# A change to a kernel

A Trainium2 kernel in raw Bass. Each change is traced through the code before it is run; then its result is given, and at the end why.

## The inputs

From the reference program:

~~~python
kernel_name = 'mk_macaron_d1_jaxref_r8_1f7a91'
~~~

The reference program's inputs, by name, type and shape:

~~~text
L0_attn_x: float32 [1, 2048, 128]
L0_attn_in_proj_w: float32 [128, 288]
L0_attn_conv_w: float32 [4, 1, 288]
L0_attn_conv_b: float32 [288]
L0_attn_theta: float32 [1, 1, 32, 4, 4]
L0_attn_decay_slopes: float32 [28]
L0_attn_anchor_slopes: float32 [4]
L0_attn_score_scale: float32 [32]
L0_attn_deriv_logits: float32 [3]
L0_attn_norm_scale: float32 [32]
L0_attn_W_re: float32 [16, 4]
L0_attn_W_im: float32 [16, 4]
L0_attn_out_proj_w: float32 [128, 128]
L0_ffn_gate_w: float32 [8, 128]
L0_ffn_gate_b: float32 [8]
L0_ffn_w1: float32 [8, 512, 128]
L0_ffn_b1: float32 [8, 512]
L0_ffn_w2: float32 [8, 128, 512]
L0_ffn_b2: float32 [8, 128]
~~~

## The kernel

This version passes the check below. Parts that the changes do not touch are left out, as marked.

~~~python
from contextlib import ExitStack
import numpy as np
import concourse.bass as bass
from concourse import mybir
F32 = mybir.dt.float32
BF16 = mybir.dt.bfloat16
I32 = mybir.dt.int32
ALU = mybir.AluOpType
ACT = mybir.ActivationFunctionType
AX = mybir.AxisListType
P = 128
L = 2048
D = 128
NT = L // P
GT = 4
NG = NT // GT
CH = GT * P
E = 8
HID = 512
HC = HID // P
NBLK = NT + E - 1
RING = 6
LEAD = 3
TURNS = (NBLK - LEAD) // RING
TAIL = LEAD + TURNS * RING
K = 32
H = D // K
M = 4
ACT_M = (M, M, M, M)
A = 4
CK = 4
PAD = CK - 1
TOTAL = 2 * D + K
V_TILES = (3, 2, 3, 2)
EPS = 1e-5
ROUND = 12582912.0
ROUND_POS = 8388608.0
TWO_PI = float(np.nextafter(np.float32(2 * np.pi), np.float32(0)))
RSQRT_SEED = float(0x5F3759DF)
S_DIV = 1.0 / (2.0 * H * M)
class Steps:
    def __init__(self, engine, semaphore):
        self.engine, self.semaphore, self.count = engine, semaphore, 0
    def did(self, instruction):
        self.count += 1
        instruction.then_inc(self.semaphore, 1)
    def wait(self):
        self.engine.wait_ge(self.semaphore, self.count)
    def then(self, instruction):
        self.did(instruction)
        self.wait()
def build(nc, x, gate_w, gate_b, w1, b1, w2, b2, in_w, conv_w, conv_b, theta, score_par, deriv,
          norm_scale, w_reim, out_w, out):
    with ExitStack() as ctx:
        def sb(name, shape, dt=F32):
            return ctx.enter_context(nc.sbuf_tensor(name, shape, dt))
        def pb(name, shape=(P, 512), dt=F32):
            return ctx.enter_context(nc.psum_tensor(name, list(shape), dt))
        def sem(name):
            return ctx.enter_context(nc.semaphore(name))
        pairs = nc.dram_tensor("pairs", (L, 2 * D), F32, kind="Internal").ap()
        x1_rows = nc.dram_tensor("x1_rows", (L, D), F32, kind="Internal").ap()
        pairs_v = pairs.rearrange("(n p) (i d) -> p n i d", p=P, i=2)
        w1_sb = sb("w1_sb", [P, E, HID])
        w2_sb = sb("w2_sb", [P, E, HC, D])
        b1_sb = sb("b1_sb", [P, E, HC])
        b2_sb = sb("b2_sb", [P, E, D])
        gw_sb = sb("gw_sb", [P, K])
        gb_sb = sb("gb_sb", [P, E])
        inw_sb = sb("inw_sb", [P, TOTAL])
        cw_sb = sb("cw_sb", [P, CK, 2 * D])
        cbv_sb = sb("cbv_sb", [P, 2])
        th_sb = sb("th_sb", [P, M])
        sp_sb = sb("sp_sb", [P, CK + 3])
        dl_sb = sb("dl_sb", [P, 3])
        dmix = sb("dmix", [P, 8])
        ns_sb = sb("ns_sb", [P, 2, M])
        wri_sb = sb("wri_sb", [P, 2, M, H])
        wbd_sb = sb("wbd_sb", [P, 2 * M, K, H])
        ow_sb = sb("ow_sb", [P, D])
        ident = sb("ident", [P, P])
        head_mask = sb("head_mask", [P, K])
        fold = sb("fold", [P, K])
        before = sb("before", [P, P], BF16)
        ones_b = sb("ones_b", [P, P], BF16)
        first_tile = sb("first_tile", [P, E, NT])
        rev_e = sb("rev_e", [P, E])
        ones_e = sb("ones_e", [P, E])
        blk_no = sb("blk_no", [P, NBLK])
        tok_no = sb("tok_no", [P, 1])
        tile_no = sb("tile_no", [P, NT])
        slot_no = sb("slot_no", [P, P, NT], BF16)
        no_tok = sb("no_tok", [P, NBLK])
        half_pi = sb("half_pi", [P, 1])
        round_c = sb("round_c", [P, 1])
        expand = sb("expand", [P, P])
        tw = sb("tw", [P, CH])
        anchor = sb("anchor", [P, 4])
        head_i = sb("head_i", [P, 1], I32)
        xr = sb("xr", [P, NT, D])
        xn = sb("xn", [P, NT, D])
        rows = sb("rows", [P, RING, 2, D])
        res = sb("res", [P, NBLK, D])
        st = sb("st", [P, NT, 6])
        ln = sb("ln", [P, 8, NT])
        lg = sb("lg", [P, E, NT])
        oh = sb("oh", [P, E, NT], BF16)
        rt = sb("rt", [P, 2, E, NT])
        re8 = sb("re8", [P, 4, E])
        mx = sb("mx", [P, NT])
        slot_b = sb("slot_b", [P, NT])
        slot_s = sb("slot_s", [P, NT], BF16)
        inv = sb("inv", [P, 2, NBLK])
        tok_i = sb("tok_i", [P, NBLK], I32)
        cmp_b = sb("cmp_b", [1, NBLK, E])
        exp_f = sb("exp_f", [1, NBLK])
        exp_i = sb("exp_i", [1, NBLK], I32)
        xT = sb("xT", [P, PAD + L])
        xsT = sb("xsT", [P, 2, P])
        w1_now = sb("w1_now", [P, 2, HID])
        hT = sb("hT", [P, 2, HID])
        zs = sb("zs", [P, PAD + CH])
        sx = sb("sx", [P, CH])
        pw = sx
        val = sb("val", [P, 2, CH])
        gate = sb("gate", [P, NG, CH])
        in_blk = val[:, :, :].rearrange("p i n -> p (i n)").bitcast(BF16)[:, 0:NT * 3 * NBLK].rearrange(
            "p (n i b) -> p n i b", i=3, b=NBLK)
        ub = sb("ub", [P, M, CH])
        vb = sb("vb", [P, M, CH])
        sn = res[:, 0:NT, :].rearrange("p n d -> p (n d)").rearrange("p (m t) -> p m t", m=M)
        cs = sb("cs", [P, 2, M, CH])
        pos = hT[:, 0, :]
        ga = sb("ga", [P, 2, CH])
        g_sb = w1_now[:, 1, :]
        den = sb("den", [P, CH])
        earlier = sb("earlier", [P, P])
        ygt = hT[:, 1, :]
        imb = sb("imb", [P, M, CH])
        num = sb("num", [P, 2 * M, CH])
        carry = sb("carry", [P, 2 * M, 1])
        sq = sb("sq", [P, 2 * M, CH])
        nw = sb("nw", [P, 3, P + 2 * GT])
        rs = rows[:, 0:2, :, :].rearrange("p r i (k h) -> p (r i) k h", h=H)
        ln1 = sb("ln1", [P, 5])
        p_t = pb("p_t")
        p_m = pb("p_m")
        p_a = pb("p_a")
        p_b = pb("p_b")
        p_c = pb("p_c")
        p_d = pb("p_d")
        p_y = pb("p_y")
        p_x = pb("p_x")
        in_slot = w1_now[:, :, :].rearrange("p i n -> p (i n)").bitcast(BF16).rearrange("p (s n) -> p s n", n=NT)
        INV = p_c[:, 0:2 * NBLK].rearrange("p (i b) -> p i b", b=NBLK)
        p_h = (p_a, p_b)
        p_xs, p_ys = (p_x, p_t), (p_y, p_m)
        p_hd = (p_y, p_x)
        p_rs = (p_d, p_d, p_d, p_c)
        squares_of = lambda c: (ub, vb) if c == NG - 1 else (sq[:, 0:M, :], sq[:, M:2 * M, :])
        p_turned = lambda q: (p_t, p_d, p_c, p_b)[q % NG] if q < 2 * NG or q == 3 * NG - 1 else p_t
        LOG = p_a[:, 0:P].rearrange("p (n e) -> p n e", e=E)
        RANK = p_m[:, P:2 * P].rearrange("p (e n) -> p e n", e=E)
        TOT = p_m[:, 2 * P:3 * P].rearrange("p (e n) -> p e n", e=E)
        BEFORE = p_m[:, 0:1]
        SQS = p_m[:, 3 * P:4 * P]
        s_x = [sem(f"s_x{g}") for g in range(NG)]
        s_gate = sem("s_gate")
        s_small = sem("s_small")
        s_w1 = sem("s_w1")
        s_w2 = sem("s_w2")
        s_b = sem("s_b")
        s_pairs = sem("s_pairs")
        s_x1 = [sem(f"s_x1{g}") for g in range(NG)]
        s_rows = [sem(f"s_rows{i}") for i in range(RING)]
        s_scat = sem("s_scat")
        ones_ready = sem("ones_ready")
        const_ready = sem("const_ready")
        pos_ready = sem("pos_ready")
        wz_ready = sem("wz_ready")
        wri_ready = sem("wri_ready")
        wbd_ready = sem("wbd_ready")
        th_ready = sem("th_ready")
        pre_dve = sem("pre_dve")
        pre_act = sem("pre_act")
        xn_ready = sem("xn_ready")
        xna_ready = sem("xna_ready")
        rstd_ready = sem("rstd_ready")
        xt_done = sem("xt_done")
        xT_ready = sem("xT_ready")
        xTv_ready = sem("xTv_ready")
        lgT_done = sem("lgT_done")
        lgT_ready = sem("lgT_ready")
        lg_done = sem("lg_done")
        oh_ready = sem("oh_ready")
        rank_done = sem("rank_done")
        slot_ready = sem("slot_ready")
        in_blk_ready = sem("in_blk_ready")
        in_slot_ready = sem("in_slot_ready")
        inv_done = sem("inv_done")
        tok_ready = sem("tok_ready")
        b2_ready = sem("b2_ready")
        ids_ready = sem("ids_ready")
        tx_done = sem("tx_done")
        xsT_ready = sem("xsT_ready")
        h_done = sem("h_done")
        w1_ready = sem("w1_ready")
        hT_ready = sem("hT_ready")
        y_done = sem("y_done")
        xb_ready = sem("xb_ready")
        yb_ready = sem("yb_ready")
        x_ready = sem("x_ready")
        zs_ready = sem("zs_ready")
        dmix_ready = sem("dmix_ready")
        s_done = sem("s_done")
        sx_ready = sem("sx_ready")
        ex_ready = sem("ex_ready")
        pw_ready = sem("pw_ready")
        zv_done = sem("zv_done")
        zg_done = sem("zg_done")
        pwp_done = sem("pwp_done")
        val_ready = sem("val_ready")
        gate_ready = sem("gate_ready")
        ua_ready = sem("ua_ready")
        v_ready = sem("v_ready")
        poly_ready = sem("poly_ready")
        parts_done = sem("parts_done")
        parts_ready = sem("parts_ready")
        r_ready = sem("r_ready")
        abs_ready = sem("abs_ready")
        sin_ready = sem("sin_ready")
        cos_ready = sem("cos_ready")
        g_ready = sem("g_ready")
        im_ready = sem("im_ready")
        re_ready = sem("re_ready")
        re_sums = sem("re_sums")
        im_sums = sem("im_sums")
        sums_ready = sem("sums_ready")
        before_done = sem("before_done")
        den_ready = sem("den_ready")
        den2_ready = sem("den2_ready")
        sq_ready = sem("sq_ready")
        w_done = sem("w_done")
        sq_done = sem("sq_done")
        root_ready = sem("root_ready")
        rs_ready = sem("rs_ready")
        rsp_done = sem("rsp_done")
        yt_ready = sem("yt_ready")
        o_done = sem("o_done")
        dve_step = sem("dve_step")
        pool_step = sem("pool_step")
        N_SMALL = 10 * 16
        def xn_waits(engine, q, n):
            f, g = divmod(q, NG)
            if f < 2:
                by_v = sum(V_TILES) * f + sum(V_TILES[:g])
                engine.wait_ge(xn_ready, by_v + min(n + 1, V_TILES[g]))
                if n >= V_TILES[g]:
                    engine.wait_ge(xna_ready, GT * q - by_v + n + 1 - V_TILES[g])
            elif g == NG - 1:
                engine.wait_ge(xn_ready, 2 * sum(V_TILES) + n + 1)
            else:
                engine.wait_ge(xna_ready, 2 * (NT - sum(V_TILES)) + GT * g + n + 1)
        block = ctx.enter_context(nc.Block())
        @block.sync
        def _(sp):
            x_v = x.rearrange("(n p) d -> p n d", p=P)
            x1_v = x1_rows.rearrange("(n p) d -> p n d", p=P)
            for g in range(NG):
                sp.dma_start(xr[:, GT * g:GT * (g + 1), :], x_v[:, GT * g:GT * (g + 1), :]).then_inc(s_x[g], 16)
            sp.wait_ge(ones_ready, 2)
            sp.dma_start(gw_sb[:, 0:E], gate_w).then_inc(s_gate, 16)
            sp.dma_start(gb_sb[:, :], gate_b.broadcast_to([P, E])).then_inc(s_gate, 16)
            for dst, src in ((inw_sb[:, :], in_w),
                             (cw_sb[:, :, :].rearrange("p a b -> p (a b)"), conv_w.broadcast_to([P, CK * 2 * D])),
                             (cbv_sb[:, 0:1], conv_b[:, 0:D].rearrange("a p -> p a")),
                             (cbv_sb[:, 1:2], conv_b[:, D:2 * D].rearrange("a p -> p a")),
                             (th_sb[:, :], theta), (sp_sb[:, :], score_par),
                             (dl_sb[:, :], deriv.broadcast_to([P, 3])),
                             (ns_sb[:, :, :], norm_scale), (wri_sb[:, :, :, :], w_reim),
                             (ow_sb[:, :], out_w)):
                sp.dma_start(dst, src).then_inc(s_small, 16)
            sp.dma_start(w1_sb[:, :, :], w1).then_inc(s_w1, 16)
            sp.dma_start(b1_sb[:, :, :], b1).then_inc(s_b, 16)
            sp.dma_start(b2_sb[:, :, :].rearrange("p e d -> p (e d)"), b2.broadcast_to([P, E * D])).then_inc(s_b, 16)
            def store_pairs(f):
                for g in range(NG):
                    t = slice(GT * g, GT * (g + 1))
                    if f == 0:
                        sp.wait_ge(s_x[g], 16)
                        xn_waits(sp, g, GT - 1)
                    else:
# ... lines 293 to 304 left out
        def _(pool):
# ... lines 306 to 333 left out
            steps.wait()
            g_.memset(first_tile[:, :, 0:1], 0.0).then_inc(const_ready, 1)
            pool.wait_ge(const_ready, 1)
            pool.wait_ge(xn_ready, sum(V_TILES))
            steps.did(g_.memset(head_mask[:, :], 1.0))
# ... lines 339 to 361 left out
            def token_blocks(f):
                pool.wait_ge(slot_ready, f + 1)
                col = lambda ap: ap.rearrange("p (n a) -> p n a", a=1).broadcast_to([P, NT, NBLK])
                g_.tensor_tensor(in_blk[:, :, 0, :], in_blk[:, :, 2, :], col(tile_no[:, :]), ALU.mult).then_inc(in_blk_ready, 1)
            def blocks(f):
                b0 = NBLK * f
                dst = (x1_rows, out)[f]
                def gather(b):
                    g_.indirect_dma_start(out=rows[:, b % RING, :, :].rearrange("p i d -> p (i d)"), out_offset=None, in_=pairs[:, :],
                                          in_offset=bass.IndirectOffsetOnAxis(ap=tok_i[:, b:b + 1], axis=0),
                                          bounds_check=L - 1, oob_is_err=False).then_inc(s_rows[b % RING], 16)
                def scatter(b):
                    pool.wait_ge(yb_ready, b + b0 + 1)
                    g_.indirect_dma_start(out=dst[:, :], out_offset=bass.IndirectOffsetOnAxis(ap=tok_i[:, b:b + 1], axis=0),
                                          in_=res[:, b, :], in_offset=None,
                                          bounds_check=L - 1, oob_is_err=False).then_inc(s_scat, 16)
                pool.wait_ge(tok_ready, f + 1)
                pool.wait_ge(s_pairs, 16 * 2 * NG * (f + 1))
                for b in range(RING):
                    gather(b)
                for b in range(NBLK):
                    scatter(b)
                    if b + RING < NBLK:
                        gather(b + RING)
# ... lines 386 to 405 left out
        def _(act):
            def normalise(f):
                act.wait_ge(rstd_ready, f + 1)
                if f:
                    act.wait_ge(xt_done, NG)
                    act.wait_ge(s_pairs, 16 * 2 * NG)
                for g in range(NG):
                    for n in range(GT * g + V_TILES[g], GT * (g + 1)):
                        nc.scalar.activation(xn[:, n, :], xr[:, n, :], ACT.Identity, scale=ln[:, 6, n:n + 1],
                                             bias=ln[:, 3, n:n + 1]).then_inc(xna_ready, 1)
            def expand_rs(c):
                act.wait_ge(root_ready, 2 + c + 1)
                if c >= 1:
                    act.wait_ge(rsp_done, c)
                nc.scalar.copy(rs[:, :, :, :].rearrange("p n k h -> p (n k) h"),
                               nw[:, 1, 0:P].rearrange("p (m a) -> p m a", a=1).broadcast_to([P, P, H])).then_inc(rs_ready, 1)
            def normalise_group(g):
                act.wait_ge(rstd_ready, 3 + g)
                act.wait_ge(xt_done, 2 * NG)
                for n in range(GT):
                    nc.scalar.activation(xn[:, GT * g + n, :], xr[:, GT * g + n, :], ACT.Identity, scale=nw[:, 1, P + n:P + n + 1],
                                         bias=ln[:, 3, n:n + 1]).then_inc(xna_ready, 1)
            def to_free(q):
                g = q % NG
                act.wait_ge(xt_done, q + 1)
                nc.scalar.copy(xT[:, PAD + CH * g:PAD + CH * (g + 1)], p_turned(q)[:, :]).then_inc(xT_ready, 1)
            def tokens_in_block(f):
                act.wait_ge(slot_ready, f + 1)
                act.wait_ge(const_ready, 1)
                nc.scalar.activation(in_blk[:, :, 1, :], in_blk[:, :, 2, :], ACT.Identity, scale=tok_no[:, 0:1]).then_inc(in_blk_ready, 1)
            normalise(0)
# ... lines 437 to 447 left out
            def blocks(f):
                b0 = NBLK * f
                def copy_x(b, r):
                    act.wait_ge(tx_done, b + b0 + 1)
                    if isinstance(b, int) and r + b0 >= 2:
                        act.wait_ge(h_done, b + b0 - 1)
                    nc.scalar.copy(xsT[:, r % 2, :], p_xs[r % 2][:, 0:P]).then_inc(xsT_ready, 1)
                def copy_w1(b, r):
                    e = act.value_load(exp_i[0:1, bass.ds(b, 1)], min_val=0, max_val=E - 1)
                    if isinstance(b, int) and r + b0 >= 2:
                        act.wait_ge(h_done, b + b0 - 1)
                    nc.scalar.copy(w1_now[:, r % 2, :], w1_sb[:, bass.ds(e, 1), :].rearrange("p a h -> p (a h)")).then_inc(w1_ready, 1)
                act.wait_ge(tok_ready, f + 1)
                if f == 0:
                    act.wait_ge(s_w1, 16)
                copy_w1(0, 0)
                copy_x(0, 0)
                copy_w1(1, 1)
                copy_x(1, 1)
                for b in range(LEAD):
                    copy_x(b + 2, b + 2)
                    copy_w1(b + 2, b + 2)
                with act.Fori(0, TURNS) as t:
                    for r in range(LEAD, LEAD + RING):
                        copy_x(t * RING + (r + 2), r + 2)
                        copy_w1(t * RING + (r + 2), r + 2)
            def values(c):
                act.wait_ge(zv_done, c + 1)
                if c >= 2:
                    act.wait_ge(poly_ready, c - 1)
                    act.wait_ge(ua_ready, sum(ACT_M[:c - 1]))
                nc.scalar.activation(val[:, c % 2, :], p_a[:, :], ACT.Identity, bias=cbv_sb[:, 0:1]).then_inc(val_ready, 1)
            def score_copy():
                act.wait_ge(s_done, 1)
                nc.scalar.copy(zs[:, 0:PAD], p_y[:, 0:PAD]).then_inc(zs_ready, 1)
                nc.scalar.copy(zs[:, PAD:PAD + CH], p_x[:, :]).then_inc(zs_ready, 1)
            def score_exp():
                act.wait_ge(sx_ready, 1)
                nc.scalar.activation(sx[:, :], sx[:, :], ACT.Exp).then_inc(ex_ready, 1)
            def gates(c):
                act.wait_ge(zg_done, c + 1)
                nc.scalar.activation(gate[:, c, :], p_b[:, :], ACT.Silu, bias=cbv_sb[:, 1:2]).then_inc(gate_ready, 1)
            def phases(c):
                act.wait_ge(val_ready, c + 1)
                if c >= 1:
                    act.wait_ge(r_ready, c)
                act.wait_ge(th_ready, 1)
                for m in range(M - ACT_M[c], M):
                    nc.scalar.activation(ub[:, m, :], val[:, c % 2, :], ACT.Identity, scale=th_sb[:, m:m + 1]).then_inc(ua_ready, 1)
            def round_phase(c):
                act.wait_ge(ua_ready, sum(ACT_M[:c + 1]))
                if c >= 1:
                    act.wait_ge(sin_ready, c)
                nc.scalar.activation(vb[:, :, :], ub[:, :, :], ACT.Identity, bias=round_c[:, :]).then_inc(v_ready, 1)
# ... lines 502 to 511 left out
            def den_squares():
                act.wait_ge(den_ready, 1)
                nc.scalar.activation(den[:, :], den[:, :], ACT.Square, scale=float(np.sqrt(EPS / S_DIV))).then_inc(den2_ready, 1)
# ... lines 515 to 525 left out
            def folded_squares(c):
                act.wait_ge(parts_done, c + 1)
                nc.scalar.copy(squares_of(c)[0][:, 0, :], p_m[:, :]).then_inc(parts_ready, 1)
# ... lines 529 to 573 left out
        def _(pe):
            mm = nc.tensor.matmul
            def keep_warm(n):
                ones = ones_b[:, :].rearrange("p (a n) -> p a n", a=1).broadcast_to([P, GT, P])
                for _ in range(n):
                    mm(p_b[:, :], ones_b[:, :], ones, start=True, stop=True)
            def turn(q):
                if 2 * NG < q < 3 * NG - 1:
                    pe.wait_ge(xT_ready, q - NG)
                for n in range(GT):
                    xn_waits(pe, q, n)
                    last = nc.tensor.transpose(p_turned(q)[:, P * n:P * (n + 1)], xn[:, GT * (q % NG) + n, :], ident[:, :])
                last.then_inc(xt_done, 1)
# ... lines 587 to 597 left out
            def logits(q):
                g = q % NG
                xT_wait(q)
                if q >= 2 * NG:
                    pe.wait_ge(val_ready, NG)
                for n in range(GT * g, GT * (g + 1)):
                    last = mm(LOG[:, n, :], xT[:, PAD + P * n:PAD + P * (n + 1)], gw_sb[:, 0:E], start=True, stop=True)
                last.then_inc(lg_done, 1)
# ... lines 606 to 615 left out
            def ranks(f):
                pe.wait_ge(oh_ready, f + 1)
                oh_v = oh[:, :, :].rearrange("p e n -> p (e n)")
                mm(p_m[:, P:2 * P], before[:, :], oh_v, start=True, stop=True)
                mm(p_m[:, 2 * P:3 * P], ones_b[:, :], oh_v, start=True, stop=True).then_inc(rank_done, 1)
            def slot_tokens(f):
                pe.wait_ge(in_blk_ready, 2 * (f + 1))
                pe.wait_ge(in_slot_ready, f + 1)
                for n in range(NT):
                    last = mm(p_c[:, 0:2 * NBLK], in_slot[:, :, n], in_blk[:, n, 0:2, :].rearrange("p i b -> p (i b)"),
                              start=(n == 0), stop=(n == NT - 1))
                last.then_inc(inv_done, 1)
            def blocks(f):
                b0 = NBLK * f
                def turn_x(b, r, t=0):
                    gathers = f * ((NBLK - r % RING + RING - 1) // RING) + r // RING + 1
                    pe.wait_ge(s_rows[r % RING], t * 16 + 16 * gathers)
                    nc.tensor.transpose(p_xs[r % 2][:, 0:P], rows[:, r % RING, 0, :], ident[:, :]).then_inc(tx_done, 1)
                def expert(b):
                    return pe.value_load(exp_i[0:1, bass.ds(b, 1)], min_val=0, max_val=E - 1)
                def hidden(b, r):
                    pe.wait_ge(xsT_ready, b + b0 + 1)
                    pe.wait_ge(w1_ready, b + b0 + 1)
                    for j in range(HC):
                        last = mm(p_h[r % 2][:, P * j:P * (j + 1)], w1_now[:, r % 2, P * j:P * (j + 1)], xsT[:, r % 2, :], start=True, stop=True)
                    last.then_inc(h_done, 1)
                def expert_out(b, r, e):
                    pe.wait_ge(hT_ready, b + b0 + 1)
                    if r + b0 >= 2:
                        pe.wait_ge(yb_ready, b + b0 - 1)
                    for j in range(HC):
                        last = mm(p_ys[r % 2][:, 0:P], hT[:, r % 2, P * j:P * (j + 1)],
                                  w2_sb[:, bass.ds(e, 1), j, :].rearrange("p a d -> p (a d)"),
                                  start=(j == 0), stop=(j == HC - 1))
                    last.then_inc(y_done, 1)
                pe.wait_ge(ids_ready, f + 1)
                turn_x(0, 0)
                turn_x(1, 1)
                hidden(0, 0)
                pe.wait_ge(s_w2, 16)
                for b in range(LEAD):
                    e = expert(b)
                    turn_x(b + 2, b + 2)
                    hidden(b + 1, b + 1)
                    expert_out(b, b, e)
                with pe.Fori(0, TURNS) as t:
                    for r in range(LEAD, LEAD + RING):
                        e = expert(t * RING + r)
                        turn_x(t * RING + (r + 2), r + 2, t)
                        hidden(t * RING + (r + 1), r + 1)
                        expert_out(t * RING + r, r, e)
                for b in range(TAIL, NBLK):
                    if b + 1 < NBLK:
                        hidden(b + 1, b + 1)
                    expert_out(b, b, expert(b))
            def scores():
                for c in range(NG):
                    mm(p_x[K * c:K * (c + 1), :], inw_sb[:, 2 * D:TOTAL], xT[:, PAD + CH * c:PAD + CH * (c + 1)], start=True, stop=True)
                    last = mm(p_y[K * c:K * (c + 1), 0:PAD], inw_sb[:, 2 * D:TOTAL], xT[:, CH * c:CH * c + PAD], start=True, stop=True)
                last.then_inc(s_done, 1)
            def project_values(c):
                if c >= 1:
                    pe.wait_ge(val_ready, c)
                for j in range(CK):
                    last = mm(p_a[:, :], cw_sb[:, j, 0:D], xT[:, CH * c + j:CH * c + j + CH], start=(j == 0), stop=(j == CK - 1))
                last.then_inc(zv_done, 1)
            def project_gates(c):
                if c >= 1:
                    pe.wait_ge(gate_ready, c)
                for j in range(CK):
                    last = mm(p_b[:, :], cw_sb[:, j, D:2 * D], xT[:, CH * c + j:CH * c + j + CH], start=(j == 0), stop=(j == CK - 1))
                last.then_inc(zg_done, 1)
            def spread(dst, src):
                return nc.tensor.transpose(dst, src.rearrange("p k h -> p (k h)"), ident[:, :])
            def weights(c):
                pe.wait_ge(pw_ready, 1)
                if c >= 1:
                    pe.wait_ge(g_ready, c)
                rows_c = slice(K * c, K * (c + 1))
                mm(p_c[:, :], expand[rows_c, :], pw[rows_c, :], start=True, stop=True).then_inc(pwp_done, 1)
            def group_sums():
                pe.wait_ge(sums_ready, 1)
                mm(BEFORE, earlier[:, :], den[:, CH - 1:CH], start=True, stop=True).then_inc(before_done, 1)
# ... lines 699 to 708 left out
            def square_sums(c):
                pe.wait_ge(den2_ready, 1)
                pe.wait_ge(parts_ready, c + 1)
                parts = squares_of(c)[0][:, 0, :]
                for n in range(GT):
                    t, rows_c = slice(P * n, P * (n + 1)), slice(K * c, K * (c + 1))
                    mm(SQS[:, K * n:K * (n + 1)], parts[:, t], fold[:, :], start=True, stop=False)
                    last = mm(SQS[:, K * n:K * (n + 1)], den[rows_c, t], ident[rows_c, rows_c], start=False, stop=True)
                last.then_inc(sq_done, 1)
# ... lines 718 to 725 left out
                last.then_inc(rsp_done, 1)
            def heads(c):
                if c >= 2:
                    pe.wait_ge(yt_ready, c - 1)
                else:
                    pe.wait_ge(zs_ready, 2)
                if c >= 1:
                    square_parts(c - 1)
                for i in range(2 * M):
                    if i < M:
                        pe.wait_ge(re_sums, M * c + i + 1)
                    else:
                        if i == M and c >= 1:
                            square_sums(c - 1)
                        pe.wait_ge(im_sums, M * c + i - M + 1)
                    last = mm(p_hd[c % 2][:, :], wbd_sb[:, i, :, :].rearrange("p k h -> p (k h)"), num[:, i, :],
                              start=(i == 0), stop=(i == 2 * M - 1))
                last.then_inc(w_done, 1)
            def outputs(c):
                pe.wait_ge(yt_ready, c + 1)
                if c == NG - 1:
                    pe.wait_ge(x_ready, c)
                for n in range(GT):
                    last = mm(p_d[:, P * n:P * (n + 1)], ygt[:, P * n:P * (n + 1)], ow_sb[:, :], start=True, stop=True)
                last.then_inc(o_done, 1)
            pe.wait_ge(ones_ready, 1)
            pe.wait_ge(s_x[0], 16)
            keep_warm(18)
            pe.wait_ge(const_ready, 1)
            for q in range(NG):
                turn(q)
            all_logits()
            ranks(0)
            keep_warm(20)
            slot_tokens(0)
            keep_warm(16)
            blocks(0)
            pe.wait_ge(s_x1[0], 16)
            keep_warm(24)
            turn(NG)
            turn(NG + 1)
            turn(NG + 2)
            turn(NG + 3)
            pe.wait_ge(wz_ready, 1)
            pe.wait_ge(wbd_ready, 2 * M)
            xT_wait(NG)
            project_values(0)
            xT_wait(NG + 1)
            xT_wait(2 * NG - 1)
            scores()
            project_values(1)
            project_gates(0)
            weights(0)
            project_values(2)
            group_sums()
            weights(1)
            project_gates(1)
            project_values(3)
            for c in range(NG - 1):
                heads(c)
                if c == NG - 2:
                    project_gates(NG - 1)
                if c >= 1:
                    spread_rs(c - 1)
                if c + 2 < NG:
                    weights(c + 2)
                if c == 2:
                    turn(2 * NG)
                if c >= 1:
                    outputs(c - 1)
                if c == 0:
                    project_gates(2)
            heads(NG - 1)
            pe.wait_ge(gate_ready, NG)
            keep_warm(8)
            spread_rs(NG - 2)
            square_parts(NG - 1)
            square_sums(NG - 1)
            keep_warm(4)
            outputs(NG - 2)
            logits(2 * NG)
            turn(2 * NG + 1)
            keep_warm(5)
            spread_rs(NG - 1)
            keep_warm(2)
            outputs(NG - 1)
            logits(2 * NG + 1)
            keep_warm(22)
            turn(3 * NG - 2)
            turn(3 * NG - 1)
            logits(3 * NG - 2)
            logits(3 * NG - 1)
            ranks(1)
            keep_warm(17)
            slot_tokens(1)
            keep_warm(20)
            blocks(1)
        @block.vector
        def _(dve):
            steps, roots = Steps(dve, dve_step), Steps(dve, root_ready)
            v = nc.vector
            ts, tt, stt = v.tensor_scalar, v.tensor_tensor, v.scalar_tensor_tensor
            def over(ap, n):
                return ap.rearrange("p (a m) -> p a m", a=1).broadcast_to([ap.shape[0], n, ap.shape[1]])
            def each(ap, n):
                return ap.rearrange("p (m a) -> p m a", a=1).broadcast_to([ap.shape[0], ap.shape[1], n])
            def rsqrt(y, a, t):
                steps.then(ts(y.bitcast(I32), a.bitcast(I32), -0.5, RSQRT_SEED, ALU.mult, ALU.add))
                for i in range(3):
                    steps.then(stt(t, y, -0.5, y, ALU.mult, ALU.mult))
                    steps.then(tt(t, t, a, ALU.mult))
                    (roots if i == 2 else steps).then(stt(y, t, 1.5, y, ALU.add, ALU.mult))
            def row_stats(n0, nt, loads=None):
                for n in range(n0, n0 + nt):
                    if loads and n % GT == 0:
                        dve.wait_ge(loads[n // GT], 16)
                    steps.did(v.bn_stats(st[:, n, :], xr[:, n, :]))
            def moments(n0, nt, var):
                tiles, at = slice(0, nt), slice(n0, n0 + nt)
                steps.wait()
                steps.did(tt(ln[:, 0, tiles], st[:, at, 1], st[:, at, 4], ALU.subtract))
                steps.did(tt(ln[:, 1, tiles], st[:, at, 1], st[:, at, 4], ALU.add))
                steps.then(tt(ln[:, 2, tiles], st[:, at, 2], st[:, at, 5], ALU.add))
                steps.did(stt(ln[:, 3, tiles], ln[:, 0, tiles], 0.25, ln[:, 0, tiles], ALU.mult, ALU.mult))
                steps.did(ts(ln[:, 4, tiles], ln[:, 1, tiles], 0.5, None, ALU.mult))
                steps.then(ts(ln[:, 2, tiles], ln[:, 2, tiles], 1.0 / D, EPS, ALU.mult, ALU.add))
                steps.then(tt(var, ln[:, 2, tiles], ln[:, 3, tiles], ALU.add))
            def normalise(q, n0, rstd, ahead=0):
                tiles = range(V_TILES[q % NG] if q < 2 * NG else GT)
                for n in tiles:
                    ts(xn[:, n0 + n, :], xr[:, n0 + n, :], ln[:, 4, ahead + n:ahead + n + 1], rstd[:, ahead + n:ahead + n + 1],
                       ALU.subtract, ALU.mult).then_inc(xn_ready, 1)
            def norm(f):
                row_stats(0, NT, (s_x, s_x1)[f])
                moments(0, NT, ln[:, 5, :])
                rsqrt(ln[:, 6, :], ln[:, 5, :], ln[:, 7, :])
                stt(ln[:, 3, :], ln[:, 4, :], -1.0, ln[:, 6, :], ALU.mult, ALU.mult).then_inc(rstd_ready, 1)
                if f:
                    dve.wait_ge(xt_done, NG)
                    dve.wait_ge(s_pairs, 16 * 2 * NG)
                for g in range(NG):
                    normalise(NG * f + g, GT * g, ln[:, 6, :], GT * g)
            def route(f):
                dve.wait_ge(lg_done, NG * f + 1)
                if f == 0:
                    dve.wait_ge(s_gate, 32)
                    dve.wait_ge(const_ready, 1)
                by_token = lg[:, :, :].rearrange("p e n -> p n e")
                if f == 0:
                    steps.then(tt(lg[:, :, :].rearrange("p e (c n) -> p c n e", c=NG),
                                  p_a[:, :].rearrange("p (n c k) -> p c n k", n=GT, c=NG)[:, :, :, 0:E],
                                  gb_sb[:, :].rearrange("p (a b e) -> p a b e", a=1, b=1).broadcast_to([P, NG, GT, E]), ALU.add))
                else:
                    steps.then(tt(by_token, LOG, over(gb_sb[:, :], NT), ALU.add))
                steps.then(v.tensor_reduce(mx[:, :], by_token, AX.X, ALU.max))
                steps.then(tt(rt[:, 0, :, :], lg[:, :, :], over(mx[:, :], E), ALU.is_equal))
                steps.then(tt(rt[:, 0, :, :], rt[:, 0, :, :], each(rev_e[:, :], NT), ALU.mult))
                steps.then(v.tensor_reduce(mx[:, :], rt[:, 0, :, :].rearrange("p e n -> p n e"), AX.X, ALU.max))
                tt(oh[:, :, :], rt[:, 0, :, :], over(mx[:, :], E), ALU.is_equal).then_inc(oh_ready, 1)
                dve.wait_ge(rank_done, f + 1)
                steps.then(v.tensor_tensor_scan(rt[:, 1, :, :].rearrange("p e n -> p (e n)"),
                                                first_tile[:, :, :].rearrange("p e n -> p (e n)"),
                                                p_m[:, 2 * P:3 * P], 0.0, ALU.mult, ALU.add))
                steps.did(tt(rt[:, 0, :, :], rt[:, 1, :, :], TOT, ALU.subtract))
                steps.then(ts(re8[:, 0, :], rt[:, 1, :, NT - 1], 1.0 / P, 0.5 - 1.0 / (2 * P), ALU.mult, ALU.add))
                steps.did(tt(rt[:, 0, :, :], rt[:, 0, :, :], RANK, ALU.add))
                steps.then(ts(re8[:, 0, :], re8[:, 0, :], ROUND_POS, ROUND_POS, ALU.add, ALU.subtract))
                steps.then(v.tensor_tensor_scan(re8[:, 1, :], ones_e[:, :], re8[:, 0, :], 0.0, ALU.mult, ALU.add))
                steps.then(tt(re8[:, 2, :], re8[:, 1, :], re8[:, 0, :], ALU.subtract))
                steps.then(stt(rt[:, 0, :, :], each(re8[:, 2, :], NT), float(P), rt[:, 0, :, :], ALU.mult, ALU.add))
                steps.then(tt(rt[:, 0, :, :], rt[:, 0, :, :], oh[:, :, :], ALU.mult))
                steps.then(v.tensor_reduce(mx[:, :], rt[:, 0, :, :].rearrange("p e n -> p n e"), AX.X, ALU.add))
                steps.then(ts(slot_b[:, :], mx[:, :], 1.0 / P, 1.0 / (2 * P) - 0.5, ALU.mult, ALU.add))
                steps.then(ts(slot_b[:, :], slot_b[:, :], ROUND, ROUND, ALU.add, ALU.subtract))
                tt(in_blk[:, :, 2, :], each(slot_b[:, :], NBLK), over(blk_no[:, :], NT), ALU.is_equal).then_inc(slot_ready, 1)
                steps.then(stt(slot_s[:, :], slot_b[:, :], -float(P), mx[:, :], ALU.mult, ALU.add))
                tt(in_slot, over(slot_s[:, :], P), slot_no[:, :, :], ALU.is_equal).then_inc(in_slot_ready, 1)
                steps.then(tt(cmp_b[:, :, :], each(blk_no[0:1, :], E), over(re8[0:1, 1, :], NBLK), ALU.is_ge))
                steps.then(v.tensor_reduce(exp_f[:, :], cmp_b[:, :, :], AX.X, ALU.add))
                ts(exp_i[:, :], exp_f[:, :], float(E - 1), None, ALU.min).then_inc(ids_ready, 1)
                dve.wait_ge(inv_done, f + 1)
                steps.then(stt(inv[:, 0, :], INV[:, 0, :], 0.0, no_tok[:, :], ALU.is_equal, ALU.mult))
                steps.then(stt(inv[:, 0, :], INV[:, 0, :], float(P), inv[:, 0, :], ALU.mult, ALU.add))
                stt(tok_i[:, :], inv[:, 0, :], -float(P), INV[:, 1, :], ALU.add, ALU.add).then_inc(tok_ready, 1)
                dve.wait_ge(ids_ready, f + 1)
                dve.wait_ge(tok_ready, f + 1)
            def blocks(f):
                b0 = NBLK * f
                def relu(b, r):
                    e = dve.value_load(exp_i[0:1, bass.ds(b, 1)], min_val=0, max_val=E - 1)
                    dve.wait_ge(h_done, b + b0 + 1)
                    if isinstance(b, int) and r + b0 >= 2:
                        dve.wait_ge(y_done, b + b0 - 1)
                    for j in range(HC):
                        last = ts(hT[:, r % 2, P * j:P * (j + 1)], p_h[r % 2][:, P * j:P * (j + 1)],
                                  b1_sb[:, bass.ds(e, 1), j], 0.0, ALU.add, ALU.max)
                    last.then_inc(hT_ready, 1)
                    return e
                def add_x(b, r, e):
                    tt(rows[:, r % RING, 1, :], rows[:, r % RING, 1, :],
                       b2_sb[:, bass.ds(e, 1), :].rearrange("p a d -> p (a d)"), ALU.add).then_inc(xb_ready, 1)
                def sums(b, r):
                    dve.wait_ge(y_done, b + b0 + 1)
                    dve.wait_ge(xb_ready, b + b0 + 1)
                    stt(res[:, bass.ds(b, 1), :].rearrange("p a d -> p (a d)"), p_ys[r % 2][:, 0:P], 0.5,
                        rows[:, r % RING, 1, :], ALU.mult, ALU.add).then_inc(yb_ready, 1)
                if f == 0:
                    dve.wait_ge(s_b, 32)
                    dve.wait_ge(b2_ready, 1)
                add_x(0, 0, relu(0, 0))
                for b in range(LEAD):
                    add_x(b + 1, b + 1, relu(b + 1, b + 1))
                    sums(b, b)
                with dve.Fori(0, TURNS) as t:
                    for r in range(LEAD, LEAD + RING):
                        e = relu(t * RING + (r + 1), r + 1)
                        add_x(t * RING + (r + 1), r + 1, e)
                        sums(t * RING + r, r)
                for b in range(TAIL, NBLK):
                    if b + 1 < NBLK:
                        add_x(b + 1, b + 1, relu(b + 1, b + 1))
                    sums(b, b)
            def prelude():
                dve.wait_ge(s_small, N_SMALL)
                dve.wait_ge(pos_ready, NG)
                slope = sp_sb[:, CK + 2:CK + 3]
                ts(ln1[:, 0:1].bitcast(I32), slope.bitcast(I32), 0x7FFFFFFF, None, ALU.bitwise_and).then_inc(pre_dve, 1)
                steps.then(v.tensor_reduce(dmix[:, 0:1], dl_sb[:, :], AX.X, ALU.max))
                ts(dl_sb[:, :], dl_sb[:, :], dmix[:, 0:1], None, ALU.subtract).then_inc(pre_dve, 1)
                steps.then(ts(head_i[:, :], head_i[:, :], K - 1, None, ALU.bitwise_and))
                steps.then(ts(anchor[:, 0:1], head_i[:, :], float(K - A), None, ALU.is_ge))
                steps.did(ts(anchor[:, 1:2], anchor[:, 0:1], 2.0, -1.0, ALU.mult, ALU.add))
                steps.then(ts(anchor[:, 2:3], anchor[:, 0:1], -float(L - 1), float(L - 1), ALU.mult, ALU.add))
                steps.did(ts(pos[:, :], pos[:, :], anchor[:, 1:2], anchor[:, 2:3], ALU.mult, ALU.add))
                dve.wait_ge(pre_act, 1)
                steps.then(ts(ln1[:, 2:3], ln1[:, 1:2], 2.0, None, ALU.add))
                steps.then(v.reciprocal(ln1[:, 2:3], ln1[:, 2:3]))
                steps.then(tt(ln1[:, 1:2], ln1[:, 1:2], ln1[:, 2:3], ALU.mult))
                steps.then(tt(ln1[:, 2:3], ln1[:, 1:2], ln1[:, 1:2], ALU.mult))
                steps.then(ts(ln1[:, 3:4], ln1[:, 2:3], 1.0 / 15, None, ALU.mult))
                for n in range(13, 1, -2):
                    steps.then(stt(ln1[:, 3:4], ln1[:, 3:4], 1.0 / n, ln1[:, 2:3], ALU.add, ALU.mult))
                steps.then(stt(ln1[:, 3:4], ln1[:, 3:4], 1.0, ln1[:, 1:2], ALU.add, ALU.mult))
                steps.then(ts(ln1[:, 4:5], slope, 0.0, None, ALU.max))
                stt(ln1[:, 0:1], ln1[:, 3:4], -2.0, ln1[:, 4:5], ALU.mult, ALU.subtract).then_inc(pre_dve, 1)
                dve.wait_ge(pre_act, 2)
                steps.then(v.tensor_reduce(dmix[:, 1:2], dl_sb[:, :], AX.X, ALU.add))
                steps.then(v.reciprocal(dmix[:, 2:3], dmix[:, 1:2]))
                steps.then(ts(dmix[:, 3:6], dl_sb[:, :], dmix[:, 2:3], None, ALU.mult))
                ts(dmix[:, 6:7], dmix[:, 5:6], -1.0, None, ALU.mult).then_inc(dmix_ready, 1)
                dve.wait_ge(dmix_ready, 1)
            def attention_weights():
                tt(cw_sb[:, :, :], cw_sb[:, :, :], over(inw_sb[:, 0:2 * D], CK), ALU.mult).then_inc(wz_ready, 1)
                dve.wait_ge(wri_ready, 1)
                for i in range(2 * M):
                    tt(wbd_sb[:, i, :, :], over(wri_sb[:, i // M, i % M, :], K), each(head_mask[:, :], H), ALU.mult).then_inc(wbd_ready, 1)
            def score_weights():
                tap = lambda j: sp_sb[:, j:j + 1]
                dve.wait_ge(zs_ready, 2)
                steps.then(ts(sx[:, :], zs[:, PAD:PAD + CH], tap(CK - 1), sp_sb[:, CK:CK + 1], ALU.mult, ALU.add))
                for j in range(CK - 1):
                    steps.then(stt(sx[:, :], zs[:, j:j + CH], tap(j), sx[:, :], ALU.mult, ALU.add))
                steps.then(ts(sx[:, :], sx[:, :], sp_sb[:, CK + 1:CK + 2], -20.0, ALU.mult, ALU.max))
                ts(sx[:, :], sx[:, :], 20.0, None, ALU.min).then_inc(sx_ready, 1)
            def time_weights():
                dve.wait_ge(ex_ready, 1)
                dve.wait_ge(pre_act, 3)
                tt(pw[:, :], sx[:, :], tw[:, :], ALU.mult).then_inc(pw_ready, 1)
            def reduce_phase(c):
                dve.wait_ge(v_ready, c + 1)
                stt(vb[:, :, :], vb[:, :, :], ROUND, ub[:, :, :], ALU.subtract, ALU.subtract).then_inc(r_ready, 1)
            def envelope(c):
                dve.wait_ge(poly_ready, c + 1)
                dve.wait_ge(pwp_done, c + 1)
                stt(g_sb, ga[:, c % 2, :], dmix[:, 3:4], p_c[:, :], ALU.add, ALU.mult).then_inc(g_ready, 1)
            def den_sums():
                v.tensor_tensor_scan(den[:, :], pw[:, :], pw[:, :], 0.0, ALU.add, ALU.bypass).then_inc(sums_ready, 1)
                dve.wait_ge(before_done, 1)
                ts(den[:, :], den[:, :], BEFORE, 1e-4, ALU.add, ALU.max).then_inc(den_ready, 1)
            def real(c):
                dve.wait_ge(cos_ready, c + 1)
                dve.wait_ge(g_ready, c + 1)
                tt(cs[:, c % 2, :, :], cs[:, c % 2, :, :], over(g_sb, M), ALU.mult).then_inc(re_ready, 1)
            def imag(c):
                dve.wait_ge(sin_ready, c + 1)
                tt(imb[:, :, :], sn[:, :, :], over(g_sb, M), ALU.mult).then_inc(im_ready, 1)
            def running_sums(c):
                dve.wait_ge(re_ready, c + 1)
                if c >= 1:
                    dve.wait_ge(sq_ready, 2 * c)
                    dve.wait_ge(w_done, c)
                for m in range(M):
                    v.tensor_tensor_scan(num[:, m, :], cs[:, c % 2, m, :], cs[:, c % 2, m, :], carry[:, m, :], ALU.add, ALU.bypass).then_inc(re_sums, 1)
                dve.wait_ge(im_ready, c + 1)
                for m in range(M):
                    v.tensor_tensor_scan(num[:, M + m, :], imb[:, m, :], imb[:, m, :], carry[:, M + m, :], ALU.add, ALU.bypass).then_inc(im_sums, 1)
                dve.wait_ge(re_sums, M * (c + 1))
                dve.wait_ge(im_sums, M * (c + 1))
                steps.then(v.tensor_copy(carry[:, 0:2 * M, :], num[:, 0:2 * M, CH - 1:CH]))
            def attend(c):
                dve.wait_ge(o_done, c + 1)
                t = slice(GT * c, GT * (c + 1))
                tt(xr[:, t, :], xr[:, t, :], p_d[:, :].rearrange("p (n d) -> p n d", d=D), ALU.add).then_inc(x_ready, 1)
            def group_stats(c):
                dve.wait_ge(x_ready, c + 1)
                row_stats(GT * c, GT)
            def tail(c_rs, c_ln):
                if c_ln is not None:
                    moments(GT * c_ln, GT, nw[:, 0, P:P + GT])
                dve.wait_ge(sq_done, c_rs + 1)
                steps.then(ts(nw[:, 0, 0:P], SQS, S_DIV, None, ALU.mult))
                used = slice(0, P if c_ln is None else P + GT)
                if c_rs:
                    dve.wait_ge(rs_ready, c_rs)
                rsqrt(nw[:, 1, used], nw[:, 0, used], nw[:, 2, used])
                if c_ln is not None:
                    stt(ln[:, 3, 0:GT], ln[:, 4, 0:GT], -1.0, nw[:, 1, P:P + GT], ALU.mult, ALU.mult).then_inc(rstd_ready, 1)
            def norm_last():
                dve.wait_ge(xna_ready, 2 * (NT - sum(V_TILES)) + GT * (NG - 2))
                pair = slice(P, P + 2 * GT)
                moments(NT - 2 * GT, 2 * GT, nw[:, 0, pair])
                rsqrt(nw[:, 1, pair], nw[:, 0, pair], nw[:, 2, pair])
                stt(ln[:, 3, 0:GT], ln[:, 4, 0:GT], -1.0, nw[:, 1, P:P + GT], ALU.mult, ALU.mult).then_inc(rstd_ready, 1)
                dve.wait_ge(xt_done, 2 * NG)
                normalise(3 * NG - 1, NT - GT, nw[:, 1, pair], GT)
                to_free(3 * NG - 1)
            def gate_heads(c):
                dve.wait_ge(w_done, c + 1)
                dve.wait_ge(gate_ready, c + 1)
                if c >= 1:
                    dve.wait_ge(o_done, c)
                steps.then(tt(ygt, gate[:, c, :], p_hd[c % 2][:, :], ALU.mult))
            def scale_heads(c):
                dve.wait_ge(rsp_done, c + 1)
                tt(ygt, ygt, p_rs[c][:, :], ALU.mult).then_inc(yt_ready, 1)
            def to_free(q):
                g = q % NG
                dve.wait_ge(xt_done, q + 1)
                v.tensor_copy(xT[:, PAD + CH * g:PAD + CH * (g + 1)], p_turned(q)[:, :]).then_inc(xTv_ready, 1)
            norm(0)
            to_free(2)
            to_free(3)
            prelude()
            route(0)
            attention_weights()
            blocks(0)
            norm(1)
            to_free(NG + 2)
            to_free(NG + 3)
            score_weights()
            reduce_phase(0)
            time_weights()
            envelope(0)
            den_sums()
            real(0)
            imag(0)
            reduce_phase(1)
            for c in range(NG):
                running_sums(c)
                if c + 1 < NG:
                    envelope(c + 1)
                    real(c + 1)
                    imag(c + 1)
                if c >= 2:
                    attend(c - 2)
                    group_stats(c - 2)
                if c >= 1:
                    tail(c - 1, c - 2 if c >= 2 else None)
                if c + 2 < NG:
                    reduce_phase(c + 2)
                if c >= 1:
                    gate_heads(c - 1)
                    scale_heads(c - 1)
            tail(NG - 1, None)
            gate_heads(NG - 1)
            attend(NG - 2)
            scale_heads(NG - 1)
            group_stats(NG - 2)
            attend(NG - 1)
            group_stats(NG - 1)
            norm_last()
            route(1)
            blocks(1)
def kernel(**inputs):
    import concourse.bacc as _bacc
    from concourse.bass_utils import run_bass_kernel_spmd as _run
    a = {k.removeprefix("L0_"): np.asarray(v) for k, v in inputs.items()}
    wri = np.stack([a["attn_W_re"].reshape(H, M, H), a["attn_W_im"].reshape(H, M, H)], axis=1)
    slopes = np.concatenate([a["attn_decay_slopes"], a["attn_anchor_slopes"]])
    ns = a["attn_norm_scale"].reshape(2, H, M).transpose(1, 0, 2)
    heads = np.concatenate([a["attn_conv_w"].reshape(CK, TOTAL)[:, 2 * D:], a["attn_conv_b"][None, 2 * D:],
                            a["attn_score_scale"][None], slopes[None]]).T
    arrays = {
        "x": a["attn_x"].reshape(L, D),
        "gate_w": a["ffn_gate_w"].T,
        "gate_b": a["ffn_gate_b"].reshape(1, E),
        "w1": a["ffn_w1"].transpose(2, 0, 1),
        "b1": a["ffn_b1"].reshape(E, HC, P).transpose(2, 0, 1),
        "w2": a["ffn_w2"].reshape(E, D, HC, P).transpose(3, 0, 2, 1),
        "b2": a["ffn_b2"].reshape(1, E * D),
        "in_w": a["attn_in_proj_w"],
        "conv_w": a["attn_conv_w"].reshape(CK, TOTAL)[:, :2 * D].reshape(1, CK * 2 * D),
        "conv_b": a["attn_conv_b"].reshape(1, TOTAL),
        "theta": a["attn_theta"].reshape(K * H, M),
        "score_par": np.broadcast_to(heads, (NG, K, CK + 3)).reshape(P, CK + 3),
        "deriv": a["attn_deriv_logits"].reshape(1, 3),
        "norm_scale": np.broadcast_to(ns, (K, H, 2, M)).reshape(P, 2, M),
        "w_reim": np.broadcast_to(wri, (K, H, 2, M, H)).reshape(P, 2, M, H),
        "out_w": a["attn_out_proj_w"],
    }
    arrays = {k: np.ascontiguousarray(v) for k, v in arrays.items()}
    nc = _bacc.Bacc("TRN2", target_bir_lowering=False, num_devices=1)
    args = [nc.dram_tensor(f"in_{k}", v.shape, mybir.dt.from_np(v.dtype), kind="ExternalInput").ap()
            for k, v in arrays.items()]
    out = nc.dram_tensor("out_x", (L, D), F32, kind="ExternalOutput").ap()
    build(nc, *args, out)
    r = _run(nc, [{f"in_{k}": v for k, v in arrays.items()}], core_ids=[0])
    return r.results[0]["out_x"].reshape(1, L, D)
~~~

## The check

Each version is built for the chip and then run in the instruction-level simulator with its race detector on. The run must end, and the outputs must be finite and agree with the reference within bounds. A version can fail by a data race, a semaphore race, a deadlock, NaN or inf, wrong values, a read of memory that it has not written, or a refusal by the build. The simulator fills memory that was never written with NaN and refuses most reads of bytes that still belong to an earlier tile.

## Change 1, to the kernel above

~~~diff
--- before.py
+++ after.py
@@ -143,6 +143,7 @@
         nw = sb("nw", [P, 3, P + 2 * GT])
         rs = rows[:, 0:2, :, :].rearrange("p r i (k h) -> p (r i) k h", h=H)
         ln1 = sb("ln1", [P, 5])
+        slope = sp_sb[:, CK + 2:CK + 3]
         p_t = pb("p_t")
         p_m = pb("p_m")
         p_a = pb("p_a")
@@ -869,7 +870,6 @@
                 dve.wait_ge(lg_done, NG * f + 1)
                 if f == 0:
                     dve.wait_ge(s_gate, 32)
-                    dve.wait_ge(const_ready, 1)
                 by_token = lg[:, :, :].rearrange("p e n -> p n e")
                 if f == 0:
                     steps.then(tt(lg[:, :, :].rearrange("p e (c n) -> p c n e", c=NG),
@@ -945,10 +945,10 @@
                     if b + 1 < NBLK:
                         add_x(b + 1, b + 1, relu(b + 1, b + 1))
                     sums(b, b)
-            def prelude():
+            def time_axis():
                 dve.wait_ge(s_small, N_SMALL)
                 dve.wait_ge(pos_ready, NG)
-                slope = sp_sb[:, CK + 2:CK + 3]
+                dve.wait_ge(const_ready, 1)
                 ts(ln1[:, 0:1].bitcast(I32), slope.bitcast(I32), 0x7FFFFFFF, None, ALU.bitwise_and).then_inc(pre_dve, 1)
                 steps.then(v.tensor_reduce(dmix[:, 0:1], dl_sb[:, :], AX.X, ALU.max))
                 ts(dl_sb[:, :], dl_sb[:, :], dmix[:, 0:1], None, ALU.subtract).then_inc(pre_dve, 1)
@@ -957,6 +957,7 @@
                 steps.did(ts(anchor[:, 1:2], anchor[:, 0:1], 2.0, -1.0, ALU.mult, ALU.add))
                 steps.then(ts(anchor[:, 2:3], anchor[:, 0:1], -float(L - 1), float(L - 1), ALU.mult, ALU.add))
                 steps.did(ts(pos[:, :], pos[:, :], anchor[:, 1:2], anchor[:, 2:3], ALU.mult, ALU.add))
+            def softplus():
                 dve.wait_ge(pre_act, 1)
                 steps.then(ts(ln1[:, 2:3], ln1[:, 1:2], 2.0, None, ALU.add))
                 steps.then(v.reciprocal(ln1[:, 2:3], ln1[:, 2:3]))
@@ -968,6 +969,7 @@
                 steps.then(stt(ln1[:, 3:4], ln1[:, 3:4], 1.0, ln1[:, 1:2], ALU.add, ALU.mult))
                 steps.then(ts(ln1[:, 4:5], slope, 0.0, None, ALU.max))
                 stt(ln1[:, 0:1], ln1[:, 3:4], -2.0, ln1[:, 4:5], ALU.mult, ALU.subtract).then_inc(pre_dve, 1)
+            def derivative_mix():
                 dve.wait_ge(pre_act, 2)
                 steps.then(v.tensor_reduce(dmix[:, 1:2], dl_sb[:, :], AX.X, ALU.add))
                 steps.then(v.reciprocal(dmix[:, 2:3], dmix[:, 1:2]))
@@ -1063,10 +1065,12 @@
                 dve.wait_ge(xt_done, q + 1)
                 v.tensor_copy(xT[:, PAD + CH * g:PAD + CH * (g + 1)], p_turned(q)[:, :]).then_inc(xTv_ready, 1)
             norm(0)
+            time_axis()
             to_free(2)
             to_free(3)
-            prelude()
+            softplus()
             route(0)
+            derivative_mix()
             attention_weights()
             blocks(0)
             norm(1)
~~~

### Trace

1. The hunks, in order.
- `slope = sp_sb[:, CK + 2:CK + 3]` moves to build scope: a view of column 6 of `sp_sb`, which has CK+3 = 7 columns.
- `route` loses `dve.wait_ge(const_ready, 1)` for f = 0.
- `prelude` becomes `time_axis`, which loses the local `slope` and gains the `const_ready` wait. It touches `ln1`, `dmix`, `dl_sb`, `head_i`, `anchor`, `pos` and `pre_dve`.
- `softplus` touches `ln1`, `pre_act` 1 and the third `pre_dve`.
- `derivative_mix` touches `dl_sb`, `dmix`, `pre_act` 2 and `dmix_ready`.
- The calls become norm(0), time_axis, to_free(2), to_free(3), softplus, route(0), derivative_mix, attention_weights.

2. Is `slope` legal and filled under its new name? It is an access pattern, so creating it early reads nothing. The bytes come from the `sp_sb` DMA, one of ten adding 16 to `s_small`. `time_axis` waits for N_SMALL = 160, the full total, before the first read. The read in `softplus` is later on the same engine. Operands and shapes are unchanged.

3. Does route(0) lose its order after the constants? It reads `rev_e`, `first_tile`, `ones_e`, `blk_no`, `no_tok` and `slot_no`. The Vector queue passes `dve.wait_ge(const_ready, 1)` in `time_axis` before any of route's instructions. `pos_ready` at NG = 4 is likewise still passed before route(0). Both thresholds stay ahead of the same reads, so no ordering edge is lost.

4. Can the earlier waits form a cycle? Pool waits for `const_ready` 1, then `pool.wait_ge(xn_ready, sum(V_TILES))`, which is 10. norm(0) issues 3+2+3+2 = 10 increments before `time_axis`, with no wait on transposes when f = 0. The small DMAs need `ones_ready` 2 and sit on the sync queue ahead of the pair stores. Nothing printed makes the Pool position fill or those DMAs wait on `xTv_ready`. The Pool lines between 306 and 333 are left out, so the writes of `pos` cannot be seen.

5. What do the delayed to_free(2) and to_free(3) hold up? PE turns q = 0..3 into `p_t`, `p_d`, `p_c`, `p_b`, each its own bank, needing only xn and constants. Vector then waits for `xt_done` 3 and 4 and copies out. `time_axis` touches none of these PSUM banks nor `xT`. PE is merely delayed in its logits. The `xT_wait` body is left out; both `xTv_ready` increments still arrive in the same order.

6. `time_axis` ends with `steps.did` on `pos`, unwaited. Is `pos` published too early? The two to_free copies do not count in `steps`. The first `steps.then` in `softplus` waits for a count that includes the `pos` write, and the third `pre_dve` increment comes later. A consumer at `pre_dve` 3 therefore sees `pos`. The reads of `anchor` follow `steps.then` on `anchor[:, 2:3]`, whose count also covers `anchor[:, 1:2]`.

7. Is `ln1[:, 0:1]` overwritten under ScalarE? The absolute value is published with `pre_dve` 1; the final `stt` rewrites it after `dve.wait_ge(pre_act, 1)`, as before. `dl_sb` is changed at `pre_dve` 2, whose input maximum completed through `steps.then`; the next Vector read is behind `pre_act` 2. The three `pre_dve` increments keep their order.

8. route(0) now runs before the `pre_act` 2 wait. Does it share bytes with the exponentials? It writes `lg`, `mx`, `rt`, `oh`, `re8`, `slot_b`, `slot_s`, the `in_blk` view of `val`, the `in_slot` view of `w1_now`, `cmp_b`, `exp_f`, `exp_i`, `inv` and `tok_i`. None is `dl_sb`, `dmix` or `ln1`. In its other direction, the ScalarE block at 437 to 447 is left out. Its third `pre_dve` input is issued before route(0), so a wait there for 3 can be met.

9. Could route(0) need `dmix_ready`? Its tail needs `inv_done` 1, from PE after `in_blk_ready` 2 and `in_slot_ready` 1. The printed tokens_in_block and token_blocks wait on `slot_ready` and `const_ready`, not on the mix. Only a left-out line could place a `dmix_ready` wait ahead of them; none is printed.

10. Is the mix ready for its consumers? `derivative_mix` precedes attention_weights and blocks(0). Its reciprocal and products each wait by `steps.then`, and `dve.wait_ge(dmix_ready, 1)` closes the last write. `envelope` reads `dmix[:, 3:4]` much later. `pos` aliases `hT[:, 0, :]`: the first relu waits for `h_done` 1, which needs ScalarE's copy_x(0, 0), still in the same place in its queue.

11. Every printed dependence survives. The riskiest new access is route(0)'s reading of constants without its own wait, closed by `dve.wait_ge(const_ready, 1)` in `time_axis`. The residual risk is a hidden wait on Pool or ScalarE turning the new order into a cycle. The forecast is a pass.

Verdict before the run: it passes the check (chance of passing: 88 in 100).

### Result

The version passed the check.

## Why change 1 passed

A near version failed with a data race:

~~~text
RaceCondition: Single-core race (core 0)
READ(head_i) without proper synchronization with prior op WRITE(head_i) which is Pool instruction #28, but this READ is only synchronized with Pool instructions through #11.
Prior Instruction I-146 :  PL Iota out=[dt.int32@head_i_set:[[1, 128], [1, 1]]] pattern=[[0, 1]] base=0 channel_multiplier=1  update:S[pool_step]++1
[cut]
~~~

From that version to this one:

~~~diff
--- before.py
+++ after.py
@@ -871,5 +871,4 @@
                 if f == 0:
                     dve.wait_ge(s_gate, 32)
-                    dve.wait_ge(const_ready, 1)
                 by_token = lg[:, :, :].rearrange("p e n -> p n e")
                 if f == 0:
@@ -950,4 +949,5 @@
                 dve.wait_ge(s_small, N_SMALL)
                 dve.wait_ge(pos_ready, NG)
+                dve.wait_ge(const_ready, 1)
                 ts(ln1[:, 0:1].bitcast(I32), slope.bitcast(I32), 0x7FFFFFFF, None, ALU.bitwise_and).then_inc(pre_dve, 1)
                 steps.then(v.tensor_reduce(dmix[:, 0:1], dl_sb[:, :], AX.X, ALU.max))
~~~

The place most easily broken is the read of `head_i` in `time_axis`, `steps.then(ts(head_i[:, :], head_i[:, :], K - 1, None, ALU.bitwise_and))`. In the starting kernel `prelude()` ran after `to_free(2)` and `to_free(3)`. Their waits on `xt_done` follow PE turns issued behind `pe.wait_ge(const_ready, 1)`, so that read inherited the Pool ordering. The change moves the read ahead of both copies, and that inherited edge goes.

The near version kept the Vector wait on `const_ready` only in `route`, too late for this read. Its message names the pair: the Pool Iota I-146, instruction #28, writes `head_i`, while the read is synchronised only through Pool instruction #11. Thus `pos_ready` at NG = 4 does not cover it.

This version puts `dve.wait_ge(const_ready, 1)` before the read. On Pool, `const_ready` is incremented by a memset issued after `steps.wait()`. I-146 increments `pool_step`, so that wait likely covers it; the Iota's line is left out. `route(0)` needs no second wait, since the same queue has already passed this one.

The deciding rule, that a cross-engine read needs a wait covering its writer, comes from the message and from the Trainium skill's architecture overview. The chip was not run.

The trace in hindsight. The forecast was right, but the trace never tested the access that mattered. Step 3 found the deciding wait and used it only for route's constants. Step 1 lists `head_i`, yet no later step asks who writes it. Step 5 treats moving past the copies only as a delay and misses the `xt_done` ordering they gave the old prelude.

Step 11 is false: "The riskiest new access is route(0)'s reading of constants". Route still follows both copies, hence PE's `const_ready` wait; the newly exposed read is `head_i` in `time_axis`.

Steps 4, 5, 8 and 9 rested partly on left-out Pool, ScalarE or `xT_wait` lines. The pass settles their deadlock doubts for the simulator.

To carry over. When a block moves ahead of other calls on its engine, list the waits inside the calls it passes, and check that each operand written by another engine is still covered; a wait on one producer count, such as `pos_ready`, need not cover that engine's later writes.
